# Reordering of the per-group software pipeline in the sparse path's layer loop on the tensor, scalar and vector queues

A Trainium2 kernel in raw Bass, reviewed for correctness before it was run.

## The reference

~~~python
import numpy as np
import jax
import jax.numpy as jnp
def _softmax(x, axis=-1):
    return jax.nn.softmax(x, axis=axis)
def _gelu(x):
    return jax.nn.gelu(x, approximate=True)
def _silu(x):
    return jax.nn.silu(x)
def _sigmoid(x):
    return jax.nn.sigmoid(x)
def _layernorm(x, axis=-1, eps=1e-05):
    m = jnp.mean(x, axis=axis, keepdims=True)
    v = jnp.var(x, axis=axis, keepdims=True)
    return (x - m) / jnp.sqrt(v + eps)
def _scatter_add(tgt, idx, src, axis=0):
    return tgt.at[idx].add(src)
def _segment_sum(src, seg, n):
    return jax.ops.segment_sum(src, seg, n)
kernel_name = 'mk_adj_resnorm_d4_adj_r2_daed04'
def setup_inputs(seed: int=0):
    np.random.seed(seed)
    _w = jnp.asarray
    def _rec_inputs():
        import jax
        import jax.numpy as jnp
        _gk = jax.random.key(seed)
        x = -9.806e-05 + 1 * jax.random.normal(jax.random.fold_in(_gk, 1), (4096, 64), jnp.float32)
        _w = (1.0 + jnp.arange(4096, dtype=jnp.float32)) ** (-0.5)
        _w = _w / _w.mean()
        _pij = jnp.clip(0.000488281 * _w[:, None] * _w[None, :], 0.0, 1.0)
        _a = jax.random.uniform(jax.random.fold_in(_gk, 2), (4096, 4096)) < _pij
        adj = _a.astype(jnp.int32)
        return (x, adj)
    x, adj = _rec_inputs()
    def _L0_gnn_setup():
        import jax, jax.numpy as jnp
        import numpy as np
        ALPHA = 0.2
        NEG_BIG = jnp.float32(-9000000000000000.0)
        key = jax.random.key(seed)
        k1, k2, k3, k4 = jax.random.split(key, 4)
        N, F_IN, F_OUT = (4096, 64, 64)
        inputs = jax.random.normal(k1, (N, F_IN), dtype=jnp.float32)
        adj = jax.random.randint(k2, (N, N), 0, 2, dtype=jnp.int32)
        gain = 1.414
        lim_w = gain * np.sqrt(6.0 / (F_IN + F_OUT))
        W = jax.random.uniform(k3, (F_IN, F_OUT), dtype=jnp.float32, minval=-lim_w, maxval=lim_w)
        lim_a = gain * np.sqrt(6.0 / (2 * F_OUT + 1))
        a = jax.random.uniform(k4, (2 * F_OUT, 1), dtype=jnp.float32, minval=-lim_a, maxval=lim_a)
        return {'inputs': inputs, 'adj': adj, 'W': W, 'a': a}
    _L0_gnn_all = _L0_gnn_setup()
    _L0_gnn_in = {k: v for k, v in _L0_gnn_all.items() if k in ('W', 'a')}
    del _L0_gnn_all
    def _L1_gnn_setup():
        import jax, jax.numpy as jnp
        import numpy as np
        N = 6144
        IN_C = 64
        OUT_C = 64
        NEG_INF = -1000000000.0
        key = jax.random.key(seed)
        k1, k2, k3, k4 = jax.random.split(key, 4)
        x = jax.random.normal(k1, (N, IN_C), dtype=jnp.float32)
        edge_index = jax.random.randint(k2, (N, N), 0, 2, dtype=jnp.int32)
        weight_w = jax.random.normal(k3, (IN_C, OUT_C), dtype=jnp.float32) * (1.0 / np.sqrt(IN_C))
        weight_a = jax.random.normal(k4, (2 * OUT_C, 1), dtype=jnp.float32) * (1.0 / np.sqrt(OUT_C))
        bias = jnp.zeros((OUT_C,), dtype=jnp.float32)
        return {'x': x, 'edge_index': edge_index, 'weight_w': weight_w, 'weight_a': weight_a, 'bias': bias}
    _L1_gnn_all = _L1_gnn_setup()
    _L1_gnn_in = {k: v for k, v in _L1_gnn_all.items() if k in ('weight_w', 'weight_a', 'bias')}
    del _L1_gnn_all
    def _L2_gnn_setup():
        import jax, jax.numpy as jnp
        import numpy as np
        ALPHA = 0.2
        NEG_INF = -9000000000000000.0
        key = jax.random.key(seed)
        k1, k2, k3, k4 = jax.random.split(key, 4)
        N, F_IN, F_OUT = (512, 64, 64)
        h = jax.random.normal(k1, (N, F_IN), dtype=jnp.float32)
        adj = jax.random.randint(k2, (N, N), 0, 2, dtype=jnp.int32)
        lim_W = 1.414 * np.sqrt(6.0 / (F_IN + F_OUT))
        W = jax.random.uniform(k3, (F_IN, F_OUT), minval=-lim_W, maxval=lim_W, dtype=jnp.float32)
        lim_a = 1.414 * np.sqrt(6.0 / (2 * F_OUT + 1))
        a = jax.random.uniform(k4, (2 * F_OUT, 1), minval=-lim_a, maxval=lim_a, dtype=jnp.float32)
        return {'h': h, 'adj': adj, 'W': W, 'a': a}
    _L2_gnn_all = _L2_gnn_setup()
    _L2_gnn_in = {k: v for k, v in _L2_gnn_all.items() if k in ('W', 'a')}
    del _L2_gnn_all
    def _L3_gnn_setup():
        import jax, jax.numpy as jnp
        import numpy as np
        N = 4096
        F_IN = 64
        F_OUT = 64
        NEG_SLOPE = 0.01
        MASK_FILL = -1000000000000.0
        key = jax.random.key(seed)
        k1, k2, k3, k4 = jax.random.split(key, 4)
        x = jax.random.normal(k1, (N, F_IN), dtype=jnp.float32)
        adj_matrix = jax.random.randint(k2, (N, N), 0, 2, dtype=jnp.int32)
        W = jax.random.normal(k3, (F_IN, F_OUT), dtype=jnp.float32) * (1.0 / np.sqrt(F_IN))
        a = jax.random.normal(k4, (2 * F_IN, 1), dtype=jnp.float32) * (1.0 / np.sqrt(2 * F_IN))
        return {'x': x, 'adj_matrix': adj_matrix, 'W': W, 'a': a}
    _L3_gnn_all = _L3_gnn_setup()
    _L3_gnn_in = {k: v for k, v in _L3_gnn_all.items() if k in ('W', 'a')}
    del _L3_gnn_all
    return {'x': x, 'adj': adj, 'L0_gnn_W': _L0_gnn_in['W'], 'L0_gnn_a': _L0_gnn_in['a'], 'L1_gnn_weight_w': _L1_gnn_in['weight_w'], 'L1_gnn_weight_a': _L1_gnn_in['weight_a'], 'L1_gnn_bias': _L1_gnn_in['bias'], 'L2_gnn_W': _L2_gnn_in['W'], 'L2_gnn_a': _L2_gnn_in['a'], 'L3_gnn_W': _L3_gnn_in['W'], 'L3_gnn_a': _L3_gnn_in['a']}
def reference(x, adj, L0_gnn_W, L0_gnn_a, L1_gnn_weight_w, L1_gnn_weight_a, L1_gnn_bias, L2_gnn_W, L2_gnn_a, L3_gnn_W, L3_gnn_a):
    import jax
    import jax.numpy as jnp
    def _L0_gnn_ref(inputs, adj, W, a):
        import jax, jax.numpy as jnp
        import numpy as np
        ALPHA = 0.2
        NEG_BIG = jnp.float32(-9000000000000000.0)
        Wh = inputs @ W
        F_out = W.shape[1]
        a_src = a[:F_out, 0]
        a_dst = a[F_out:, 0]
        e = (Wh @ a_src)[:, None] + (Wh @ a_dst)[None, :]
        e = jnp.where(e > 0, e, ALPHA * e)
        scores = jnp.where(adj > 0, e, NEG_BIG)
        attention = jax.nn.softmax(scores, axis=1)
        h_prime = attention @ Wh
        return jax.nn.elu(h_prime)
    def _L1_gnn_ref(x, edge_index, weight_w, weight_a, bias):
        import jax, jax.numpy as jnp
        import numpy as np
        N = 6144
        IN_C = 64
        OUT_C = 64
        NEG_INF = -1000000000.0
        wh = x @ weight_w
        a_src = weight_a[:OUT_C, 0]
        a_dst = weight_a[OUT_C:, 0]
        e = (wh @ a_src)[:, None] + (wh @ a_dst)[None, :]
        e = jax.nn.leaky_relu(e, negative_slope=0.01)
        scores = jnp.where(edge_index > 0, e, NEG_INF)
        attention = jax.nn.softmax(scores, axis=1)
        out = attention @ wh
        return out + bias
    def _L2_gnn_ref(h, adj, W, a):
        import jax, jax.numpy as jnp
        import numpy as np
        ALPHA = 0.2
        NEG_INF = -9000000000000000.0
        F_OUT = W.shape[1]
        Wh = h @ W
        a1, a2 = (a[:F_OUT, 0], a[F_OUT:, 0])
        e = (Wh @ a1)[:, None] + (Wh @ a2)[None, :]
        e = jax.nn.leaky_relu(e, negative_slope=ALPHA)
        scores = jnp.where(adj > 0, e, jnp.float32(NEG_INF))
        attention = jax.nn.softmax(scores, axis=1)
        h_prime = attention @ Wh
        return jax.nn.elu(h_prime)
    def _L3_gnn_ref(x, adj_matrix, W, a):
        import jax, jax.numpy as jnp
        import numpy as np
        N = 4096
        F_IN = 64
        F_OUT = 64
        NEG_SLOPE = 0.01
        MASK_FILL = -1000000000000.0
        h = x @ W
        a1 = a[:F_OUT, 0]
        a2 = a[F_OUT:, 0]
        f1 = h @ a1
        f2 = h @ a2
        e = jax.nn.leaky_relu(f1[:, None] + f2[None, :], NEG_SLOPE)
        e = jnp.where(adj_matrix > 0, e, MASK_FILL)
        attention = jax.nn.softmax(e, axis=1)
        h_prime = attention @ h
        return jax.nn.elu(h_prime)
    x = _layernorm(x + _L0_gnn_ref(x, adj, L0_gnn_W, L0_gnn_a), axis=-1)
    x = _layernorm(x + _L1_gnn_ref(x, adj, L1_gnn_weight_w, L1_gnn_weight_a, L1_gnn_bias), axis=-1)
    x = _layernorm(x + _L2_gnn_ref(x, adj, L2_gnn_W, L2_gnn_a), axis=-1)
    x = _layernorm(x + _L3_gnn_ref(x, adj, L3_gnn_W, L3_gnn_a), axis=-1)
    return x
_drawn_inputs = setup_inputs
def setup_inputs(seed=0):
    import zlib
    import numpy as np
    out = dict(_drawn_inputs(seed))
    spreads = {'L1_gnn_bias': (0.0, 0.1)}
    factors = {}
    for name, (base, spread) in spreads.items():
        noise = np.random.default_rng([zlib.crc32(name.encode()), seed]).standard_normal(out[name].shape)
        drawn = base * np.exp(spread * noise) if base else spread * noise
        out[name] = jnp.asarray(drawn.astype(out[name].dtype))
    for name, factor in factors.items():
        out[name] = (out[name] * factor).astype(out[name].dtype)
    return out
~~~

## The kernel before

This version passed the check below.

Parts that the change does not touch are left out, as marked.

~~~python
from contextlib import ExitStack
import numpy as np
import concourse.bass as bass
from concourse import mybir
ALU = mybir.AluOpType
ACT = mybir.ActivationFunctionType
AX = mybir.AxisListType.X
F32 = mybir.dt.float32
F16 = mybir.dt.float16
BF16 = mybir.dt.bfloat16
I32 = mybir.dt.int32
P = 128
N = 4096
F = 64
TILES = N // P
LAYERS = 4
ALPHA = [0.2, 0.01, 0.2, 0.01]
ELU = [True, False, True, True]
BIAS_LAYER = 1
EPS = 1e-5
MASKED = -1e30
FLOOR = -1e20
BITS = 16
WORDS = N // BITS
WORDS_C = P // BITS
TCOL = F
SCOL = F + 1
WX = F + 2
UNIT = 64
UNITS = [24, 11, 9, 8, 7, 7, 6, 6] + [5] * 4 + [4] * 12 + [3] * 8
ROOM = [96] + [16] * 19 + [8] * 12
_UBASE = [sum(UNITS[:k]) for k in range(TILES + 1)]
OFFSET = [_UBASE[k] * UNIT % P for k in range(TILES)]
FIRST = [_UBASE[k] * UNIT // P for k in range(TILES + 1)]
CHUNKS = [-(-(OFFSET[k] + UNITS[k] * UNIT) // P) for k in range(TILES)]
PLACE = [sum(CHUNKS[:k]) for k in range(TILES + 1)]
NCH = FIRST[TILES]
assert _UBASE[TILES] * UNIT % P == 0
MAXC = max(CHUNKS)
MAXR = max(ROOM)
TILES_OF_CHUNK = [[k for k in range(TILES) if FIRST[k] <= c < FIRST[k] + CHUNKS[k]] for c in range(NCH)]
OWN = [sum(1 for t in TILES_OF_CHUNK if t[0] == k) for k in range(TILES)]
CENTER = N // 2
BASE = 1800
assert max(UNITS) * UNIT <= BASE
BATCHES = [(0, 1), (1, 3)] + [(k, 4) for k in range(4, TILES - 4, 4)] + [(TILES - 4, 2), (TILES - 2, 2)]
BMAX = 4
PART = 16
PART_ROOM = 24
LANES = max(ROOM) // PART
SPLIT = 2
for _k, _n in BATCHES:
    assert len(set(ROOM[_k:_k + _n])) == 1 and OFFSET[_k] == 0
MAXB = max(n * ROOM[k] for k, n in BATCHES)
MAXBC = max(sum(CHUNKS[k:k + n]) for k, n in BATCHES)
CODE_BANKS = 3
GATHER_START = 3
GATHER_SHARE = 3
GROUP = 4
GROUPS = TILES // GROUP
GROUP_CHUNKS = [(FIRST[g * GROUP], FIRST[(g + 1) * GROUP]) for g in range(GROUPS)]
GROUP_PAIRS = [(PLACE[g * GROUP], PLACE[(g + 1) * GROUP]) for g in range(GROUPS)]
assert all(OFFSET[g * GROUP] == 0 for g in range(GROUPS))
GROUP_OF_CHUNK = [[g for g in range(GROUPS) if GROUP_CHUNKS[g][0] <= c < GROUP_CHUNKS[g][1]][0] for c in range(NCH)]
MAXN = max(b - a for a, b in GROUP_CHUNKS)
REACH = [32 * -(-max(ROOM[g * GROUP:(g + 1) * GROUP]) // 32) for g in range(GROUPS)]
RESET_AT = [sum(2 * r + P + 1 for r in REACH[:g]) for g in range(GROUPS + 1)]
TURN = 8
TURNS = [(p, min(TURN, GROUP_PAIRS[g][1] - p)) for g in range(GROUPS) for p in range(GROUP_PAIRS[g][0], GROUP_PAIRS[g][1], TURN)]
TURNS_OF = [[t for t, (p, n) in enumerate(TURNS) if GROUP_PAIRS[g][0] <= p < GROUP_PAIRS[g][1]] for g in range(GROUPS)]
CONST_WIDTHS = [P, P, P, WORDS_C + 1, NCH, MAXR, BITS, TILES, 2 * TILES]
# ... lines 72 to 77 left out
def gat_kernel(nc, x_in, adj, adj_t, weights, bias, consts, out):
    with ExitStack() as ctx:
        def sb(name, shape, dt):
            return ctx.enter_context(nc.sbuf_tensor(name, shape, dt))
        def bank(name):
            return ctx.enter_context(nc.psum_tensor(name, [P, 512], F32))
        def sem(name):
            return ctx.enter_context(nc.semaphore(name))
        table = [nc.dram_tensor(f"table{l}", [N, WX], F32, kind="Internal").ap() for l in range(LAYERS)]
# ... lines 87 to 99 left out
        bit_mask = sb("bit_mask", [P, BITS], I32)
        wx = sb("wx", [F, LAYERS, WX], F32)
        wt = sb("wt", [F, F], F32)
        bias_sb = sb("bias_sb", [P, F], F32)
# ... lines 104 to 199 left out
        flag_made = sem("flag_made")
        x_made = sem("x_made")
        xt_made = sem("xt_made")
        xt_copied = sem("xt_copied")
        wh_made = sem("wh_made")
        wh_copied = sem("wh_copied")
        written = sem("written")
        gathered = [sem(f"gathered{g}") for g in range(GROUPS)]
        sum_made = sem("sum_made")
        sum_copied = sem("sum_copied")
        marked = sem("marked")
        mark_turned = sem("mark_turned")
# ... lines 212 to 249 left out
        NLOAD = 4
# ... lines 251 to 255 left out
        def _(sp):
# ... lines 257 to 271 left out
            with sp.If(over_flag == 0):
                for l in range(LAYERS):
                    for g in range(GROUPS):
                        if l < LAYERS - 1:
                            n = (l + 1) * GROUPS + g
                            sp.wait_ge(wh_copied, n + 1)
                            sp.dma_start(tab_v[l + 1][:, g * GROUP:(g + 1) * GROUP, :],
                                         wh[:, g * GROUP:(g + 1) * GROUP, :]).then_inc(written, 16)
                        else:
                            sp.wait_ge(x_made, l * GROUPS + g + 1)
                            sp.dma_start(out[:, g * GROUP:(g + 1) * GROUP, :],
                                         x[:, g * GROUP:(g + 1) * GROUP, :]).then_inc(stored, 16)
                sp.wait_ge(stored, 16 * GROUPS)
                sp.wait_ge(written, 16 * (1 + (LAYERS - 1) * GROUPS))
            with sp.Else():
                for l in range(LAYERS):
                    with sp.Fori(0, TILES) as k:
                        sp.wait_ge(d_x, l * TILES + k + 1)
                        sp.dma_start(arena[:, 0, :], adj[bass.ts(k, P), :]).then_inc(d_adj, 16)
                sp.wait_ge(d_x, LAYERS * TILES + 1)
                sp.dma_start(out, x[:, :, :]).then_inc(stored, 16)
                sp.wait_ge(stored, 16)
                sp.wait_ge(written, 16)
        @block.gpsimd
        def _(pool):
# ... lines 297 to 343 left out
            with pool.If(over_flag == 0):
                for l in range(1, LAYERS):
                    pool.wait_ge(written, 16 * (1 + l * GROUPS))
                    for c in range(NCH):
# ... lines 348 to 352 left out
        def _(pe):
            def turn_rows(n, g, bank_free):
                if n >= 1:
                    pe.wait_ge(bank_free, n)
                for j in range(GROUP):
                    t = nc.tensor.transpose(xt_ps[0:F, j * P:(j + 1) * P], x[:, g * GROUP + j, :], ident[:, :])
                t.then_inc(xt_made, 1)
            def project_rows(n, l, dst=wh_ps):
                pe.wait_ge(xt_copied, n + 1)
                if n >= 1:
                    pe.wait_ge(wh_copied, n)
# ... lines 364 to 367 left out
            def sum_rows(l):
                pe.wait_ge(xt_copied, (l + 1) * GROUPS)
                pe.wait_ge(wh_copied, (l + 1) * GROUPS)
                for g in range(GROUPS):
# ... lines 372 to 374 left out
            pe.wait_ge(loaded, 16 * NLOAD)
            for l in range(LAYERS):
                if l >= 1:
                    pe.wait_ge(wx_copied, l)
                nc.tensor.transpose(xt_ps[0:F, 0:F], wx[:, l, 0:F], ident[0:F, 0:F]).then_inc(wt_done, 1)
                pe.wait_ge(wt_copied, l + 1)
                nc.tensor.matmul(wh_ps[0:F, 0:2], wt[:, :], wx[:, l, F:WX], start=True, stop=True).then_inc(wa_done, 1)
            pe.wait_ge(wx_copied, LAYERS)
            pe.wait_ge(cast_made, 1)
            def pack(k):
# ... lines 385 to 416 left out
            for b in range(len(BATCHES) + 1):
                if b < len(BATCHES):
                    k0, n = BATCHES[b]
                    for k in range(k0, k0 + n):
                        pack(k)
                        if 1 <= k <= GROUPS:
                            project_rows(k - 1, 0)
                        if k == 0:
                            pe.wait_ge(x_loaded, 16)
                        if k < GROUPS:
                            turn_rows(k, k, xt_copied)
                    first_slots(b)
                if b >= 1:
# ... lines 430 to 435 left out
            with pe.If(over_flag == 0):
# ... lines 437 to 441 left out
                        for k in tiles:
                            at = (PLACE[k] + c - FIRST[k]) * P
                            t = nc.tensor.matmul(own_ps[:, 3 * c:3 * c + 3], inrow[:, at:at + P], pieces3[:, k, 1::2],
                                                 start=(k == tiles[0]), stop=(k == tiles[-1]))
                    t.then_inc(own_spread, 1)
                def turn_marks(g):
                    a, b = GROUP_CHUNKS[g]
                    if g >= 1:
                        pe.wait_ge(mark_copied, g)
                    window(start_mark, a, b, REACH[g]).then_inc(mark_turned, 1)
                def window(src, a, b, w):
                    n = b - a
                    nc.tensor.matmul(window_ps[0:n, 0:w], src[:, a:b], ident[:, P - w:P], start=True, stop=True)
                    nc.tensor.matmul(window_ps[0:n - 1, w + P:2 * w + P], src[:, a + 2:b + 1], ident[:, 0:w],
                                     start=True, stop=True)
                    return nc.tensor.matmul(window_ps[0:n, w:w + P], src[:, a + 1:b + 1], ident[:, :],
                                            start=True, stop=True)
                def turn_slots(g):
                    for t in TURNS_OF[g]:
                        p0, n = TURNS[t]
                        if t >= 2:
                            pe.wait_ge(slots_copied, t - 1)
                        to = turn_ps[t % 2][:, :].bitcast(BF16)
                        for j in range(n):
                            ins = nc.tensor.transpose(to[:, j * P:(j + 1) * P], inrow[:, (p0 + j) * P:(p0 + j + 1) * P],
                                                      ident_b[:, :])
                        ins.then_inc(slots_turned, 1)
                def turn_edges(l, g):
                    a, b = GROUP_CHUNKS[g]
                    pe.wait_ge(edge_made, l * GROUPS + g + 1)
                    window(edge, a, b, REACH[g]).then_inc(window_made, 1)
                def turn_most(l, g):
                    a, b = GROUP_CHUNKS[g]
                    n = b - a
                    pe.wait_ge(most_made, l * GROUPS + g + 1)
                    nc.tensor.matmul(most_ps[:, 0:n], behind[0:n, 0:P], ident[0:n, 0:n],
                                     start=True, stop=True).then_inc(most_turned, 1)
                def aggregate(l, g):
                    ng = l * GROUPS + g
                    if ng >= 2:
                        pe.wait_ge(agg_read, ng - 1)
                    if l == 0:
                        pe.wait_ge(slots_copied, TURNS_OF[g][-1] + 1)
                    pe.wait_ge(weighted, ng + 1)
                    for j in range(GROUP):
                        k = g * GROUP + j
                        for c in range(CHUNKS[k]):
                            at = (PLACE[k] + c) * P
                            t = nc.tensor.matmul(agg_ps[ng % 2][:, j * (F + 1):(j + 1) * (F + 1)], slots_in[:, at:at + P],
                                                 xg[:, FIRST[k] + c, 0:F + 1],
                                                 start=(c == 0), stop=(c == CHUNKS[k] - 1))
                    t.then_inc(aggregated, 1)
                for l in range(LAYERS):
                    spread_own(l)
                    if l >= 1:
                        sum_rows(l)
                    if l == 0:
                        pe.wait_ge(marked, 1)
                        for g in range(GROUPS):
                            turn_marks(g)
                        pe.wait_ge(mark_copied, GROUPS)
                        turn_slots(0)
                    for i in range(GROUPS + 1):
                        if i < GROUPS:
                            turn_edges(l, i)
                            if l == 0 and i + 1 < GROUPS:
                                turn_slots(i + 1)
                            turn_most(l, i)
                        if i >= 1 and l < LAYERS - 1:
                            pe.wait_ge(x_made, l * GROUPS + i)
                            turn_rows((l + 1) * GROUPS + i - 1, i - 1, xt_copied)
                        if i < GROUPS:
                            aggregate(l, i)
                        if i >= 1 and l < LAYERS - 1:
                            if i == 1:
                                pe.wait_ge(sum_copied, l + 1)
                            project_rows((l + 1) * GROUPS + i - 1, l + 1)
            with pe.Else():
                for l in range(LAYERS):
                    if l > 0:
                        pe.wait_ge(d_x, l * TILES + 1)
                        for g in range(GROUPS):
                            turn_rows(l * GROUPS + g, g, wh_copied)
                            project_rows(l * GROUPS + g, l)
                    pe.wait_ge(wh_copied, (l + 1) * GROUPS)
                    for k in range(TILES):
                        n = l * TILES + k
                        if n >= 2:
                            pe.wait_ge(d_trow_copied, n - 1)
                        nc.tensor.transpose(banks[2 + n % 2][:, 0:P], tcol_wide(wh[:, k, TCOL:TCOL + 1]),
                                            ident[:, :]).then_inc(d_trow, 1)
                    with pe.Fori(0, TILES) as k:
                        pe.wait_ge(d_exp, l * TILES + k + 1)
                        p_f = arena[:, 2, :].bitcast(F32)
                        for c4 in range(TILES // 4):
                            for c in range(4):
                                t = nc.tensor.transpose(turned_ps[0][:, c * P:(c + 1) * P],
                                                        p_f[:, (4 * c4 + c) * P:(4 * c4 + c + 1) * P], ident[:, :])
                            t.then_inc(d_turned, 1)
                            pe.wait_ge(d_turned_copied, (l * TILES + k) * (TILES // 4) + c4 + 1)
                            for c in range(4):
                                t = nc.tensor.matmul(agg_ps[0][:, 0:F], dense_t[:, c * P:(c + 1) * P],
                                                     wh[:, 4 * c4 + c, 0:F],
                                                     start=(c4 + c == 0), stop=(c4 == TILES // 4 - 1 and c == 3))
                            if c4 == TILES // 4 - 1:
                                t.then_inc(d_agg, 1)
        @block.scalar
        def _(sc):
            def copy_wh(n, g, src=wh_ps):
                sc.wait_ge(wh_made, n + 1)
                nc.scalar.copy(wh[:, g * GROUP:(g + 1) * GROUP, :],
                               src[:, 0:GROUP * WX].rearrange("p (j f) -> p j f", j=GROUP)).then_inc(wh_copied, 1)
            def copy_xt(n):
                sc.wait_ge(xt_made, n + 1)
                if n >= 2:
                    sc.wait_ge(wh_made, n - 1)
                nc.scalar.activation(xt[:, n % 2, :], xt_ps[0:F, :], ACT.Copy,
                                     accum_out=xsum[:, n % GROUPS:n % GROUPS + 1]).then_inc(xt_copied, 1)
            def estimate_rstd(h, n, scale, asked, logged, answered, count):
                sc.wait_ge(asked, count)
                nc.scalar.activation(rstd[:, h, 0:n], var[:, h, 0:n], ACT.Ln, scale=scale).then_inc(logged, 1)
                sc.wait_ge(logged, count)
                nc.scalar.activation(rstd[:, h, 0:n], rstd[:, h, 0:n], ACT.Exp, scale=-0.5).then_inc(answered, 1)
            nc.scalar.preload_act_table_set("natural_log_exp_and_others")
            for l in range(LAYERS):
                sc.wait_ge(wt_done, l + 1)
                if l >= 1:
                    sc.wait_ge(wa_done, l)
                nc.scalar.copy(wt[:, :], xt_ps[0:F, 0:F]).then_inc(wt_copied, 1)
            def make_mask(k):
                sc.wait_ge(adj_loaded[k % 3], 16 * (k // 3 + 1))
                if k >= 2:
                    sc.wait_ge(codes_made, k - 1)
                nc.scalar.activation(masks[:, k % 2, :], arena[:, k % 3, :], ACT.Sign, bias=half[:, :]).then_inc(mask_made, 1)
            def slot_signs(b):
                k0, n = BATCHES[b]
                sc.wait_ge(ends_made, b + 1)
                if b == 0:
                    sc.wait_ge(slots_loaded, 32)
                if b >= 1:
                    sc.wait_ge(slots_made, k0)
                for k in range(k0, k0 + n):
                    at = (PLACE[k] - PLACE[k0]) * P
                    w = CHUNKS[k] * P
                    nc.scalar.activation(begun[:, at:at + w], slot_row[:, 0:w], ACT.Sign, bias=from_start[:, k:k + 1])
                    nc.scalar.activation(ended[:, at:at + w], slot_row[:, 0:w], ACT.Sign,
                                         bias=from_end[:, k:k + 1]).then_inc(signed, 1)
            for b in range(len(BATCHES) + 1):
                if b < len(BATCHES):
                    k0, n = BATCHES[b]
                    for k in range(k0, k0 + n):
                        make_mask(k)
                        if 1 <= k <= GROUPS:
                            copy_xt(k - 1)
                        if 2 <= k <= GROUPS + 1:
                            copy_wh(k - 2, k - 2)
                        if k == GROUPS + 1:
                            sc.wait_ge(wh_copied, GROUPS)
                            sc.dma_start(tab_v[0], wh[:, :, :]).then_inc(written, 16)
                if b >= 1:
                    slot_signs(b - 1)
            sc.wait_ge(flag_made, 1)
            over_flag = sc.value_load(flag[0:1, 0:1], min_val=0, max_val=1)
            with sc.If(over_flag == 0):
                def copy_slots(g):
                    for t in TURNS_OF[g]:
                        p0, n = TURNS[t]
                        sc.wait_ge(slots_turned, t + 1)
                        nc.scalar.activation(slots_in[:, p0 * P:(p0 + n) * P],
                                             turn_ps[t % 2][:, :].bitcast(BF16)[:, 0:n * P], ACT.Copy,
                                             scale=0.5).then_inc(slots_copied, 1)
                def exponentials(l, g):
                    a, b = GROUP_CHUNKS[g]
                    sc.wait_ge(shift_made, l * GROUPS + g + 1)
                    nc.scalar.activation(xg[:, a:b, TCOL], shifted[:, 0:b - a], ACT.Exp).then_inc(exped, 1)
                def elu_part(l, g):
                    sc.wait_ge(agg_read, l * GROUPS + g + 1)
                    nc.scalar.activation(elow[:, g % 2, :, :], num[:, g % 2, :, :], ACT.Exp).then_inc(elow_made, 1)
                for l in range(LAYERS):
                    if l == 0:
                        copy_slots(0)
                    for i in range(GROUPS + 1):
                        if l == 0 and i + 1 < GROUPS:
                            copy_slots(i + 1)
                        if i >= 1:
                            if ELU[l]:
                                elu_part(l, i - 1)
                            estimate_rstd((i - 1) % 2, GROUP, -2.0, var_made, ln_made, rstd_made, l * GROUPS + i)
                        if i < GROUPS:
                            exponentials(l, i)
                        if i >= 1 and l < LAYERS - 1:
                            copy_xt((l + 1) * GROUPS + i - 1)
                            copy_wh((l + 1) * GROUPS + i - 1, i - 1)
            with sc.Else():
                e = 0
                for l in range(LAYERS):
                    if l > 0:
                        for g in range(GROUPS):
                            copy_xt(l * GROUPS + g)
                    for k in range(TILES):
                        n = l * TILES + k
                        sc.wait_ge(d_trow, n + 1)
                        nc.scalar.copy(arena[:, 3, k * P:(k + 1) * P].bitcast(F32),
                                       banks[2 + n % 2][:, 0:P]).then_inc(d_trow_copied, 1)
                    z = arena[:, 2, :].bitcast(F32)
                    sc.wait_ge(d_trow_copied, (l + 1) * TILES)
                    sc.wait_ge(d_slope, l + 1)
                    with sc.Fori(0, TILES) as k:
                        sc.wait_ge(d_x, l * TILES + k + 1)
                        nc.scalar.activation(z, arena[:, 3, :].bitcast(F32), ACT.Identity,
                                             bias=sloped_own[:, bass.ds(k, 1)], scale=ALPHA[l]).then_inc(d_z, 1)
                        sc.wait_ge(d_max, l * TILES + k + 1)
                        nc.scalar.activation(z, arena[:, 1, :].bitcast(F32), ACT.Exp, bias=neg_max[:, 0:1],
                                             accum_out=seg_sum[:, 0:1]).then_inc(d_exp, 1)
                        for c4 in range(TILES // 4):
                            sc.wait_ge(d_turned, (l * TILES + k) * (TILES // 4) + c4 + 1)
                            nc.scalar.copy(dense_t[:, :], turned_ps[0][:, :]).then_inc(d_turned_copied, 1)
                        sc.wait_ge(d_low, l * TILES + k + 1)
                        nc.scalar.activation(elow[:, 0, 0, :], low[:, 0, 0, :], ACT.Exp).then_inc(d_elow, 1)
                        estimate_rstd(0, 1, 1.0, d_var, d_ln, d_rstd, l * TILES + k + 1)
        @block.vector
        def _(v):
            steps = [0]
            def link(ins):
                steps[0] += 1
                ins.then_inc(dve, 1)
                v.wait_ge(dve, steps[0])
            def copy_wh(n, g):
                v.wait_ge(wh_made, n + 1)
                nc.vector.tensor_copy(wh[:, g * GROUP:(g + 1) * GROUP, :],
                                      wh_ps[:, 0:GROUP * WX].rearrange("p (j f) -> p j f", j=GROUP)).then_inc(wh_copied, 1)
            nc.vector.memset(half[:, :], -0.5)
            v.wait_ge(loaded, 16 * NLOAD)
            for dst, src in [(packer, packer_f), (fix, fix_f), (ones_b, ones), (before, before_f), (ident_b, ident)]:
                t = nc.vector.tensor_copy(dst[:, :], src[:, :])
            t.then_inc(cast_made, 1)
            for l in range(LAYERS):
                v.wait_ge(wa_done, l + 1)
                nc.vector.tensor_copy(wx[:, l, TCOL:TCOL + 1], wh_ps[0:F, 1:2])
                nc.vector.tensor_copy(wx[:, l, SCOL:SCOL + 1], wh_ps[0:F, 0:1]).then_inc(wx_copied, 1)
            lane = [(dve, 0)] * max(BMAX, LANES)
            counts = {}
            def ready(j=None):
                for at in set(lane if j is None else [lane[j]]):
                    if at[1] > 0:
                        v.wait_ge(*at)
            def done(ins, j=None, signal=None):
                signal = signal or dve
                if signal is dve:
                    steps[0] += 1
                    count = steps[0]
                else:
                    count = counts[signal] = counts.get(signal, 0) + 1
                ins.then_inc(signal, 1)
                for t in range(len(lane)) if j is None else [j]:
                    lane[t] = (signal, count)
# ... lines 698 to 833 left out
            with v.If(over_flag == 0):
# ... lines 835 to 880 left out
                def weigh(l, g):
                    a, b = GROUP_CHUNKS[g]
                    v.wait_ge(exped, l * GROUPS + g + 1)
                    nc.vector.tensor_tensor(xg[:, a:b, 0:F], xg[:, a:b, 0:F],
                                            xg[:, a:b, TCOL:TCOL + 1].broadcast_to([P, b - a, F]),
                                            ALU.mult).then_inc(weighted, 1)
                def combine(l, g):
                    k0, h = g * GROUP, g % 2
                    y = num[:, h, :, :]
                    v.wait_ge(aggregated, l * GROUPS + g + 1)
                    sums = agg_ps[(l * GROUPS + g) % 2][:, 0:GROUP * (F + 1)].rearrange("p (j f) -> p j f", j=GROUP)
                    link(nc.vector.tensor_tensor(den[:, :], sums[:, :, F], lonely[:, k0:k0 + GROUP], ALU.add))
                    link(nc.vector.reciprocal(den[:, :], den[:, :]))
                    for j in range(GROUP):
                        t = nc.vector.scalar_tensor_tensor(
                            out=y[:, j, :], in0=sums[:, j, 0:F],
                            scalar=den[:, j:j + 1], in1=lone_rows[:, k0 + j, :], op0=ALU.mult, op1=ALU.add)
                    t.then_inc(agg_read, 1)
                    v.wait_ge(agg_read, l * GROUPS + g + 1)
                    xs = x[:, k0:k0 + GROUP, :]
                    if l == BIAS_LAYER:
                        link(nc.vector.tensor_tensor(y, y, bias_sb[:, :].unsqueeze(1).broadcast_to([P, GROUP, F]), ALU.add))
                    if ELU[l]:
                        nc.vector.scalar_tensor_tensor(out=res[:, h, :, :], in0=y, scalar=0.0, in1=xs,
                                                       op0=ALU.max, op1=ALU.add).then_inc(res_made, 1)
                    else:
                        nc.vector.tensor_tensor(res[:, h, :, :], y, xs, ALU.add).then_inc(res_made, 1)
                def norm_stats(l, g):
                    h = g % 2
                    y = res[:, h, :, :]
                    v.wait_ge(res_made, l * GROUPS + g + 1)
                    if ELU[l]:
                        v.wait_ge(elow_made, sum(ELU[:l]) * GROUPS + g + 1)
                        link(nc.vector.scalar_tensor_tensor(out=y, in0=elow[:, h, :, :], scalar=1.0, in1=y,
                                                            op0=ALU.min, op1=ALU.add))
                    for j in range(GROUP):
                        t = nc.vector.bn_stats(out=stats[:, j, :], in_=y[:, j, :])
                    link(t)
                    for j in range(GROUP):
                        t = nc.vector.bn_aggr(out=mean_var[:, h, j, :], in_=stats[:, j, :])
                    link(t)
                    nc.vector.tensor_scalar(var[:, h, :], mean_var[:, h, :, 1], -0.5, -0.5 * EPS, ALU.mult,
                                            ALU.add).then_inc(var_made, 1)
                    nc.vector.tensor_tensor(y, y, mean_var[:, h, :, 0].unsqueeze(2).broadcast_to([P, GROUP, F]),
                                            ALU.subtract).then_inc(centered, 1)
                def norm_rows(l, g):
                    h = g % 2
                    st, r = stat[:, h, :], rstd[:, h, :]
                    v.wait_ge(rstd_made, l * GROUPS + g + 1)
                    link(nc.vector.tensor_tensor(st, r, r, ALU.mult))
                    link(nc.vector.tensor_tensor(st, st, var[:, h, :], ALU.mult))
                    link(nc.vector.scalar_tensor_tensor(out=st, in0=st, scalar=1.5, in1=r, op0=ALU.add, op1=ALU.mult))
                    v.wait_ge(centered, l * GROUPS + g + 1)
                    nc.vector.tensor_tensor(x[:, g * GROUP:(g + 1) * GROUP, :], res[:, h, :, :],
                                            st.unsqueeze(2).broadcast_to([P, GROUP, F]), ALU.mult).then_inc(x_made, 1)
                for l in range(LAYERS):
                    if l == 0:
                        v.wait_ge(wh_copied, GROUPS)
                    else:
                        v.wait_ge(wh_copied, (l + 1) * GROUPS)
                    split_own(l)
                    if l == 0:
                        mark_starts()
                    v.wait_ge(sum_made, l + 1)
                    nc.vector.tensor_scalar(sum_wh[:, :], wh_ps[:, 0:F], 1.0 / N, None, ALU.mult).then_inc(sum_copied, 1)
                    v.wait_ge(sum_copied, l + 1)
                    read_own(l)
                    link(nc.vector.tensor_tensor(lone_rows[:, :, :],
                                                 sum_wh[:, :].unsqueeze(1).broadcast_to([P, TILES, F]),
                                                 lonely[:, :].unsqueeze(2).broadcast_to([P, TILES, F]), ALU.mult))
                    for i in range(GROUPS + 1):
                        if i < GROUPS:
                            edges(l, i)
                        if i >= 1:
                            combine(l, i - 1)
                        if i < GROUPS:
                            most(l, i)
                        if i >= 1:
                            norm_stats(l, i - 1)
                        if i < GROUPS:
                            shift(l, i)
                        if i >= 1:
                            norm_rows(l, i - 1)
                        if i < GROUPS:
                            weigh(l, i)
            with v.Else():
                nc.vector.memset(stat[:, 0, 0:1], 0.0).then_inc(d_x, 1)
                v.wait_ge(d_x, 1)
                for l in range(LAYERS):
                    if l > 0:
                        for g in range(GROUPS):
                            copy_wh(l * GROUPS + g, g)
                    v.wait_ge(wh_copied, (l + 1) * GROUPS)
                    nc.vector.tensor_scalar(sloped_own[:, :], wh[:, :, SCOL], ALPHA[l], None, ALU.mult).then_inc(d_slope, 1)
                    own = wh[:, :, SCOL]
                    trow = arena[:, 3, :].bitcast(F32)
                    adj_sb, pen, z = arena[:, 0, :], arena[:, 1, :].bitcast(F32), arena[:, 2, :].bitcast(F32)
                    per = 21
                    with v.Fori(0, TILES) as k:
                        n = [0]
                        def dlink(ins):
                            n[0] += 1
                            ins.then_inc(d_dve, 1)
                            v.wait_ge(d_dve, (l * TILES + k) * per + n[0])
                        v.wait_ge(d_adj, (l * TILES + k + 1) * 16)
                        dlink(nc.vector.tensor_scalar(pen, adj_sb, 0, MASKED, ALU.is_le, ALU.mult))
                        v.wait_ge(d_z, l * TILES + k + 1)
                        dlink(nc.vector.scalar_tensor_tensor(out=z, in0=trow, scalar=own[:, bass.ds(k, 1)], in1=z,
                                                             op0=ALU.add, op1=ALU.max))
                        dlink(nc.vector.tensor_tensor(pen, pen, z, ALU.add))
                        dlink(nc.vector.tensor_reduce(row_max[:, 0:1], pen, AX, ALU.max))
                        nc.vector.tensor_scalar(neg_max[:, 0:1], row_max[:, 0:1], -1.0, None, ALU.mult).then_inc(d_max, 1)
                        v.wait_ge(d_agg, l * TILES + k + 1)
                        dlink(nc.vector.reciprocal(den[:, 0:1], seg_sum[:, 0:1]))
                        dlink(nc.vector.tensor_scalar(num[:, 0, 0, :], agg_ps[0][:, 0:F], den[:, 0:1], None, ALU.mult))
                        xs = x[:, bass.ds(k, 1), :]
                        if l == BIAS_LAYER:
                            dlink(nc.vector.tensor_tensor(num[:, 0, 0, :], num[:, 0, 0, :], bias_sb[:, :], ALU.add))
                        nc.vector.tensor_scalar(low[:, 0, 0, :], num[:, 0, 0, :], 0.0, None, ALU.min).then_inc(d_low, 1)
                        if ELU[l]:
                            dlink(nc.vector.scalar_tensor_tensor(out=res[:, 0, 0:1, :], in0=num[:, 0, 0:1, :], scalar=0.0, in1=xs,
                                                                 op0=ALU.max, op1=ALU.add))
                            v.wait_ge(d_elow, l * TILES + k + 1)
                            dlink(nc.vector.scalar_tensor_tensor(out=res[:, 0, 0:1, :], in0=elow[:, 0, 0:1, :], scalar=-1.0,
                                                                 in1=res[:, 0, 0:1, :], op0=ALU.add, op1=ALU.add))
                        else:
                            dlink(nc.vector.tensor_tensor(res[:, 0, 0:1, :], num[:, 0, 0:1, :], xs, ALU.add))
                            v.wait_ge(d_elow, l * TILES + k + 1)
                        def last(ins):
                            ins.then_inc(d_x, 1)
                            v.wait_ge(d_x, l * TILES + k + 2)
                        center(dlink, 0, 1, d_var)
                        scale_rows(dlink, 0, 1, xs, d_rstd, l * TILES + k + 1, last)
                        while n[0] < per:
                            dlink(nc.vector.tensor_copy(stat[:, 0, 0:1], den[:, 0:1]))
def _constants():
    p = np.arange(P)
    packer = np.zeros((P, WORDS_C + 1), np.float32)
    packer[p, p % WORDS_C] = WORDS * 2.0 ** (p // WORDS_C) / 2
    packer[:, WORDS_C] = 0.5
    fix = np.zeros((3, TILES, WORDS_C + 1), np.float32)
    fix[0, :, 0:WORDS_C] = WORDS * 2.0 ** BITS / 2
    fix[1, :, 0:WORDS_C] = -WORDS / 2
    fix[2, :, 0:WORDS_C] = np.arange(WORDS).reshape(WORDS_C, TILES).T
    fix[0, :, WORDS_C] = P / 2
    slot = np.concatenate([np.arange(u * UNIT) for u in UNITS]).reshape(NCH, P).T
    def rows(a):
# ... lines 1028 to 1037 left out
def kernel(x, adj, L0_gnn_W, L0_gnn_a, L1_gnn_weight_w, L1_gnn_weight_a, L1_gnn_bias,
# ... lines 1039 to 1053 left out
    for name, a in feeds.items():
        a = _np.ascontiguousarray(a)
        arrays[f"in_{name}"] = a
        aps[name] = nc.dram_tensor(f"in_{name}", a.shape, _mybir.dt.from_np(a.dtype), kind="ExternalInput").ap()
    out = nc.dram_tensor("out_x", (P, TILES, F), _mybir.dt.float32, kind="ExternalOutput").ap()
# ... lines 1059 to 1063 left out
~~~

## The change

The change finishes group `i - 1` completely before group `i` starts its edge work. The vector queue runs `combine`, `norm_stats` and `norm_rows` back to back. The tensor queue then turns and projects the new rows at once, and the scalar queue copies them before it takes the exponentials of the next group. The aim is to have the next layer's rows of `wh` written and gathered earlier, with the arithmetic left as it was.

~~~diff
--- before.py
+++ after.py
@@ -501,22 +501,20 @@
                             turn_marks(g)
                         pe.wait_ge(mark_copied, GROUPS)
                         turn_slots(0)
                     for i in range(GROUPS + 1):
+                        if i >= 1 and l < LAYERS - 1:
+                            pe.wait_ge(x_made, l * GROUPS + i)
+                            turn_rows((l + 1) * GROUPS + i - 1, i - 1, xt_copied)
+                            if i == 1:
+                                pe.wait_ge(sum_copied, l + 1)
+                            project_rows((l + 1) * GROUPS + i - 1, l + 1)
                         if i < GROUPS:
                             turn_edges(l, i)
                             if l == 0 and i + 1 < GROUPS:
                                 turn_slots(i + 1)
                             turn_most(l, i)
-                        if i >= 1 and l < LAYERS - 1:
-                            pe.wait_ge(x_made, l * GROUPS + i)
-                            turn_rows((l + 1) * GROUPS + i - 1, i - 1, xt_copied)
-                        if i < GROUPS:
                             aggregate(l, i)
-                        if i >= 1 and l < LAYERS - 1:
-                            if i == 1:
-                                pe.wait_ge(sum_copied, l + 1)
-                            project_rows((l + 1) * GROUPS + i - 1, l + 1)
             with pe.Else():
                 for l in range(LAYERS):
                     if l > 0:
                         pe.wait_ge(d_x, l * TILES + 1)
@@ -626,13 +624,13 @@
                         if i >= 1:
                             if ELU[l]:
                                 elu_part(l, i - 1)
                             estimate_rstd((i - 1) % 2, GROUP, -2.0, var_made, ln_made, rstd_made, l * GROUPS + i)
+                            if l < LAYERS - 1:
+                                copy_xt((l + 1) * GROUPS + i - 1)
+                                copy_wh((l + 1) * GROUPS + i - 1, i - 1)
                         if i < GROUPS:
                             exponentials(l, i)
-                        if i >= 1 and l < LAYERS - 1:
-                            copy_xt((l + 1) * GROUPS + i - 1)
-                            copy_wh((l + 1) * GROUPS + i - 1, i - 1)
             with sc.Else():
                 e = 0
                 for l in range(LAYERS):
                     if l > 0:
@@ -948,21 +946,16 @@
                     link(nc.vector.tensor_tensor(lone_rows[:, :, :],
                                                  sum_wh[:, :].unsqueeze(1).broadcast_to([P, TILES, F]),
                                                  lonely[:, :].unsqueeze(2).broadcast_to([P, TILES, F]), ALU.mult))
                     for i in range(GROUPS + 1):
+                        if i >= 1:
+                            combine(l, i - 1)
+                            norm_stats(l, i - 1)
+                            norm_rows(l, i - 1)
                         if i < GROUPS:
                             edges(l, i)
-                        if i >= 1:
-                            combine(l, i - 1)
-                        if i < GROUPS:
                             most(l, i)
-                        if i >= 1:
-                            norm_stats(l, i - 1)
-                        if i < GROUPS:
                             shift(l, i)
-                        if i >= 1:
-                            norm_rows(l, i - 1)
-                        if i < GROUPS:
                             weigh(l, i)
             with v.Else():
                 nc.vector.memset(stat[:, 0, 0:1], 0.0).then_inc(d_x, 1)
                 v.wait_ge(d_x, 1)
~~~

## The check

The check is the build for the chip, then a run in the instruction-level simulator with its race detector on. The run must end, and the outputs must be finite and agree with the reference within bounds. The ways it can end:

A. it passes
B. a data race: two accesses to the same memory (SBUF, PSUM or DRAM) that nothing orders, a PSUM bank conflict among them
C. a semaphore race: a wait that different increments can meet, or an increment or clear that is not ordered with a wait and can change what the wait sees
D. deadlock or hang: instructions wait on each other for ever, whether the build finds the cycle, the simulator stops, or the run times out
E. NaN or inf turns up in an output or on the way
F. wrong values: finite, but they differ from the reference by more than the check allows
G. a read of memory that was never written or still holds another tile's data, or an access out of bounds
H. the build refuses the kernel: no space, an operand or instruction that the hardware rules do not allow, or a check of the builder such as low-precision accumulation
I. the chip stops the program with an error

## The review, before the run

**Cross-engine order in layer 0 (least trusted).** The three queues were reordered, but one pair of stages shared by the tensor and scalar queues moved on one side only.

On the tensor queue, trip `i` now begins with `pe.wait_ge(x_made, l * GROUPS + i)`, `turn_rows` and `project_rows`. Only after these come `turn_edges` and `turn_slots(i + 1)`. On the scalar queue, trip `i` still begins with `if l == 0 and i + 1 < GROUPS: copy_slots(i + 1)`, ahead of `elu_part` and `estimate_rstd`.

Turn counts follow from `UNITS`:
- Group 0 has chunks 12+6+5+4 = 27 pairs, so four turns (t = 0..3).
- Group 1 has 4+4+3+3 = 14 pairs, so two turns (t = 4, 5).
- Group 2 has 3+3+3+3 = 12 pairs, so two turns (t = 6, 7).

Trace for l = 0:
- i = 0: PE has no `x_made` wait. It runs `turn_edges(0, 0)`, `turn_slots(1)`, `turn_most` and `aggregate(0, 0)`. `slots_turned` reaches 6. ACT runs `copy_slots(0)`, `copy_slots(1)` and `exponentials(0, 0)`. DVE runs `edges`, `most`, `shift` and `weigh`. All of these complete.
- i = 1, PE: it waits for `x_made >= 1`. The shown producer is `norm_rows(0, 0)` on DVE.
- i = 1, DVE: `combine(0, 0)` completes. Since `ELU[0]` is true, `norm_stats(0, 0)` waits for `elow_made >= 1`. `norm_rows` would later also need `rstd_made >= 1`.
- i = 1, ACT: `copy_slots(2)` comes first and waits for `slots_turned >= 7`. That increment belongs to turn 6 in PE's `turn_slots(2)`, which sits behind the `x_made` wait. `elu_part(0, 0)`, which would raise `elow_made`, sits behind `copy_slots(2)`.

The cycle is ACT (`slots_turned` 7) → PE (`x_made` 1) → DVE (`elow_made` 1) → ACT. Each of these waits stands in its own engine's in-order stream, so nothing later can pass it. The Trainium skill's page on debugging hangs names exactly such an unsatisfiable set of semaphore waits as a common cause.

The old order avoided this. `turn_slots(i + 1)` preceded the `x_made` wait, so `copy_slots(i + 1)` could finish and ACT could go on.

**Is this path taken?** The loop is under `over_flag == 0`. For tile 0 the expected edge count is about 1370 against 24·64 = 1536 slots. For tile 1 it is about 600 against 704. The sparse path should therefore be chosen.

**The other queues.** SP waits for `wh_copied >= GROUPS + 1`, and Pool waits for layer 1's `written`. Both come downstream of the blocked stages, so neither can break the cycle.

**Layers 1 to 3.** `copy_slots` and `turn_slots` are absent there. `x_made` → `turn_rows` → `copy_xt` → `project_rows` → `copy_wh` → `exponentials` has a consistent order on all three engines. These layers would run if layer 0 ended.

**Buffers.**
- `xt_ps` is guarded by `xt_copied`.
- `wh_ps` is guarded by `wh_copied`, and by `sum_copied` at `i == 1`.
- `agg_ps[ng % 2]` is guarded by `agg_read`.
- The two `turn_ps` banks are guarded by `slots_copied, t - 1`.
- `num`, `res`, `var` and `rstd` keep their halves `h = g % 2` and their waits.
- Before the stall, DVE has only run group 0's stages and `combine(0, 0)`, whose read of `agg_ps` waits for `aggregated`. No new unordered access appears there.

**Counts and bounds.** Each moved block keeps its increments and its guard (`i >= 1`, `i < GROUPS`, `l < LAYERS - 1`). `aggregate` is now inside the existing `if i < GROUPS`. No semaphore gains or loses an increment.

**Shapes, dtypes, numerics.** No operand changes, so the build should accept it and the values would match if the run ended.

Chances: A 3%, B 1%, C 1%, D 93%, E 0.5%, F 0.5%, G 0.5%, H 0.3%, I 0.2%.

Forecast: D.

## The result

The version deadlocked.

~~~text
DeadlockException: Deadlock detected!
simulate(): machine quiescent with 22 timeline(s) still parked — deadlock:
  core 0 I-133: parked on SemWait { wait: SyncWait { sync_type: semaphore, id: 137, ant_name: Some("wh_copied"), wait_mode: sem_ge_imm, wait_value: Some(9), wait_reg: None }, receive_overhead_ns: 0 }
  core 0 I-3043: parked on SemWait { wait: SyncWait { sync_type: semaphore, id: 133, ant_name: Some("x_made"), wait_mode: sem_ge_imm, wait_value: Some(1), wait_reg: None }, receive_overhead_ns: 12 }
  core 0 I-5495: parked on SemWait { wait: SyncWait { sync_type: semaphore, id: 152, ant_name: Some("slots_turned"), wait_mode: sem_ge_imm, wait_value: Some(7), wait_reg: None }, receive_overhead_ns: 8 }
  core 0 I-5497: parked on DeviceAcquire { device: Engine { engine: Activation, component: WAIT_STAGE }, role: OTHER, parts: DeviceParts { mask: 65535, mode: 0 } }
  core 0 I-5499: parked on DeviceAcquire { device: Engine { engine: Activation, component: WAIT_STAGE }, role: OTHER, parts: DeviceParts { mask: 65535, mode: 0 } }
  core 0 I-5501: parked on DeviceAcquire { device: Engine { engine: Activation, component: WAIT_STAGE }, role: OTHER, parts: DeviceParts { mask: 65535, mode: 0 } }
  core 0 I-5503: parked on DeviceAcquire { device: Engine { engine: Activation, component: WAIT_STAGE }, role: OTHER, parts: DeviceParts { mask: 65535, mode: 0 } }
  core 0 I-5505: parked on DeviceAcquire { device: Engine { engine: Activation, component: WAIT_STAGE }, role: OTHER, parts: DeviceParts { mask: 65535, mode: 0 } }
  core 0 I-668: parked on SemWait { wait: SyncWait { sync_type: semaphore, id: 138, ant_name: Some("written"), wait_mode: sem_ge_imm, wait_value: Some(144), wait_reg: None }, receive_overhead_ns: 8 }
  core 0 I-7420: parked on SemWait { wait: SyncWait { sync_type: semaphore, id: 167, ant_name: Some("elow_made"), wait_mode: sem_ge_imm, wait_value: Some(1), wait_reg: None }, receive_overhead_ns: 7 }
  core 0 I-7422: parked on DeviceAcquire { device: Engine { engine: DVE, component: WAIT_STAGE }, role: OTHER, parts: DeviceParts { mask: 65535, mode: 0 } }
  core 0 I-7423: parked on DeviceAcquire { device: Engine { engine: DVE, component: WAIT_STAGE }, role: OTHER, parts: DeviceParts { mask: 65535, mode: 0 } }
  core 0 I-7424: parked on DeviceAcquire { device: Engine { engine: DVE, component: WAIT_STAGE }, role: OTHER, parts: DeviceParts { mask: 65535, mode: 0 } }
  core 0 I-7425: parked on DeviceAcquire { device: Engine { engine: DVE, component: WAIT_STAGE }, role: OTHER, parts: DeviceParts { mask: 65535, mode: 0 } }
[cut]
~~~

## The repair

A later version passed the same check. Against the failing version:

~~~diff
--- before.py
+++ after.py
@@ -613,27 +613,27 @@
                     sc.wait_ge(shift_made, l * GROUPS + g + 1)
                     nc.scalar.activation(xg[:, a:b, TCOL], shifted[:, 0:b - a], ACT.Exp).then_inc(exped, 1)
                 def elu_part(l, g):
                     sc.wait_ge(agg_read, l * GROUPS + g + 1)
                     nc.scalar.activation(elow[:, g % 2, :, :], num[:, g % 2, :, :], ACT.Exp).then_inc(elow_made, 1)
                 for l in range(LAYERS):
                     if l == 0:
                         copy_slots(0)
                     for i in range(GROUPS + 1):
-                        if l == 0 and i + 1 < GROUPS:
-                            copy_slots(i + 1)
                         if i >= 1:
                             if ELU[l]:
                                 elu_part(l, i - 1)
                             estimate_rstd((i - 1) % 2, GROUP, -2.0, var_made, ln_made, rstd_made, l * GROUPS + i)
                             if l < LAYERS - 1:
                                 copy_xt((l + 1) * GROUPS + i - 1)
                                 copy_wh((l + 1) * GROUPS + i - 1, i - 1)
+                        if l == 0 and i + 1 < GROUPS:
+                            copy_slots(i + 1)
                         if i < GROUPS:
                             exponentials(l, i)
             with sc.Else():
                 e = 0
                 for l in range(LAYERS):
                     if l > 0:
                         for g in range(GROUPS):
                             copy_xt(l * GROUPS + g)
                     for k in range(TILES):
~~~

## Which parts matter

Each of these was run through the same check:

- only the part of the repair at lines 622 to 623 (from `if l == 0 and i + 1 < GROUPS:`) of the failing version: deadlocked, as before
- only the part of the repair at lines 631 to 631 (from `if i < GROUPS:`) of the failing version: failed with a data race ("RaceCondition: Single-core race (core 0) / WRITE(arena) without proper synchronization with prior op WRITE(arena) which is Activation instruction #122, but this WRITE is only synchronized with Activation instructions through #121. / Prior Instruction I-5489 : ACT Activation wait:S[slots_turned]>=5 out=[dt.float32@arena_set+3456:[[16384, 128], [1, 1024]]] in=[dt.bfloat16@bank1_set:[[1024, 128], [1, 1024]], 0, 0.5, 0] func=ActivationFunctionType.Copy  update:S[slots_copied]++1")

## Why

The fault is a mismatch between two queues in layer 0. The change moved the tensor queue's `pe.wait_ge(x_made, l * GROUPS + i)` ahead of `turn_slots(i + 1)`. On the scalar queue, `copy_slots(i + 1)` stayed at the head of the trip, ahead of `elu_part`.

`TILES // GROUP` gives `GROUPS` = 8. `UNITS` gives group 0 27 pairs in turns 0 to 3, group 1 14 pairs in turns 4 and 5, and group 2 12 pairs starting at turn 6. Trip 0 of layer 0 has no `x_made` wait, so `turn_slots(0)` and `turn_slots(1)` raise `slots_turned` to 6. Trip 1 stands in this code order:

- **ACT:** `copy_slots(2)`, then `elu_part(0, 0)`. The first waits for `slots_turned` ≥ 7; the second raises `elow_made`.
- **PE:** the `x_made` ≥ 1 wait, then `turn_rows`, `project_rows`, `turn_edges` and `turn_slots(2)`. The last of these raises `slots_turned` to 7.
- **DVE:** `combine(0, 0)`, then `norm_stats(0, 0)`, then `norm_rows(0, 0)`. `norm_stats` waits for `elow_made` ≥ 1, because `ELU[0]` is true. `norm_rows` raises `x_made`.

Each engine's wait stands before the increment that the next engine needs. ACT waits for PE, PE for DVE and DVE for ACT. The tool parks instructions on exactly these values: `slots_turned` 7, `x_made` 1 and `elow_made` 1.

Two more parked waits lie downstream:
- SP waits for `wh_copied` ≥ 9, which is n + 1 for n = `GROUPS`.
- Pool waits for `written` ≥ 144, which is 16·(1 + 8).

The `WAIT_STAGE` entries for ACT and DVE fit later instructions queued behind the blocked ones.

The repair moves the two `copy_slots` lines below the `if i >= 1:` block and above `exponentials`. ACT then runs `elu_part`, `estimate_rstd`, `copy_xt` and `copy_wh` for group 0 before it waits for turn 6. DVE can finish `norm_rows`, PE passes `x_made`, and `turn_slots(2)` follows. Trip 0 is unaffected, since the moved-over block is empty there. This is a cure: it removes the ACT-to-PE leg of the cycle, and the repaired version passed.

The part runs show that both halves belong to one move:

- **Only the deletion deadlocked.** `copy_slots` is then called for group 0 alone, so `slots_copied` stops at 4. By the code, turn 6 waits for `slots_copied` ≥ 5 and never gets it. That run's message is not printed, so the place is a deduction.
- **Only the insertion failed with a race.** `copy_slots(1)` is then issued twice in trip 0, and the second pass writes the same columns of `slots_in` with no wait on the first write. The prior instruction printed waits for `slots_turned` ≥ 5 and writes 1024 columns, which is turn 4 with its 8 pairs. Here the check stopped on the race. The code still has the old `copy_slots(2)` ahead of `elu_part` in trip 1, so the original cycle should remain behind the race (not run).

The repair holds no unrelated lines. Within the original change, the scalar move of `copy_xt` and `copy_wh` ahead of `exponentials` does not enter the cycle. No run isolates either. Putting `turn_slots(i + 1)` ahead of the `x_made` wait on PE should also break the cycle (not run).

## On a chip

Yes, it would hang a chip too: the three waits are semaphore waits in the kernel's own engine streams, and no engine can reach the increment the next one needs. This rests on the code and on the Trainium skill's page on debugging hangs, which names unsatisfiable semaphore waits as a cause of hangs; no chip run is shown.

## The review in hindsight

The review was right in both letter and mechanism. The deciding step was to count turns from `UNITS`, so that `copy_slots(2)` became a wait for `slots_turned >= 7`. It then set that wait against `turn_slots(2)` "which sits behind the `x_made` wait" and `elu_part(0, 0)` "behind `copy_slots(2)`". All three values it named appear in the tool's message.

It also worked out from the input density that tiles 0 and 1 should fit their slots, which made the `over_flag == 0` path the likely one. It placed SP and Pool downstream as well, and their parked waits on `wh_copied` and `written` agree. No real flaw stands out.

## What to carry to other kernels

When a change reorders the stages of a software pipeline that spans several in-order queues, write out one steady-state trip per engine and check every producer and consumer pair across queues, including pairs that exist only in the first layer. If a producer moves behind a new wait, find which engine that wait depends on and whether the consumer now blocks that engine. Moving a stage means deleting it in one place and adding it in the other: here the deletion alone deadlocked, and the addition alone wrote the same buffer twice without order.
